# A change to a kernel

A Trainium2 kernel in raw Bass. Each change is traced through the code before it is run; then its result is given, and at the end why.

## The inputs

From the reference program:

~~~python
kernel_name = 'mk_cond_resid_d4_seqx_r4_9c0c0f'
~~~

The reference program's inputs, by name, type and shape:

~~~text
x: float32 [32, 64, 512]
itok_B_1_198: int32 [32]
itok_B_0_3: int32 [32]
itok_B_0_6: int32 [32]
itok_Bx257_0_4111: int32 [32, 257]
itok_B_37_3939: int32 [32]
L0_cond_weights: float32 [200, 64, 64]
L1_cond_W_base: float32 [512, 512]
L1_cond_Wt: float32 [512, 512]
L1_cond_A: float32 [4, 16, 512]
L1_cond_B_w: float32 [4, 512, 16]
L1_cond_Wp: float32 [512, 512]
L1_cond_scaling: float32 [4]
L2_cond_W: float32 [512, 512]
L2_cond_A: float32 [8, 16, 512]
L2_cond_Bm: float32 [8, 512, 16]
L2_cond_scalings: float32 [8]
L3_cond_Wq: float32 [512, 512]
L3_cond_Wk: float32 [256, 512]
L3_cond_Wv: float32 [256, 512]
L3_cond_Wo: float32 [512, 512]
L3_cond_q_norm_scale: float32 [64]
L3_cond_k_norm_scale: float32 [64]
L3_cond_k_blocks: float32 [4112, 4, 16, 64]
L3_cond_v_blocks: float32 [4112, 4, 16, 64]
~~~

## The kernel

This version passes the check below. Parts that the changes do not touch are left out, as marked.

~~~python
from contextlib import ExitStack
import numpy as np
import concourse.bass as bass
from concourse import mybir
F32 = mybir.dt.float32
F32R = mybir.dt.float32r
ARENA = 28160
I32 = mybir.dt.int32
U32 = mybir.dt.uint32
ALU = mybir.AluOpType
ACT = mybir.ActivationFunctionType
AX = mybir.AxisListType
NB, T, D, HD = 32, 64, 512, 64
NPAIR = 16
NG = 4
# ... lines 16 to 18 left out
RQ = 3
RS, RP, RT = 3, 4, 3
LT, LV, LO, LF = 3, 5, 10, 15
NSTEP = 128 + LF
LATE = 2
# ... lines 24 to 38 left out
NCF = _columns(CF, [("ident", 128), ("band", 320), ("iotac", 256), ("la", 160), ("lb", 160), ("iota16", 16),
# ... lines 40 to 53 left out
    def done(self, ins, s, *key):
        n = 1 if s in ("pe", "act", "dve", "pool") else 16
        self.count[s] = self.count.get(s, 0) + n
        ins.then_inc(self._sem(s), n)
        assert key not in self.new, key
        self.new[key] = (s, self.count[s])
    def need(self, eng, who, *key):
        s, v = self.known.get(key, ("pe", 0)) if self.known is not None else ("pe", 0)
        if self.known and key not in self.known:
            raise KeyError(key)
        if self.seen.get((who, s), 0) < v:
            self.seen[(who, s)] = v
            eng.wait_ge(self._sem(s), v)
class Ring:
    def __init__(self, banks):
        self.banks, self.n, self.readers, self.where = banks, 0, [()] * len(banks), {}
    def take(self, need, key, readers):
        i = self.n % len(self.banks)
        self.n += 1
        for r in self.readers[i]:
            need(*r)
        self.readers[i] = readers
        self.where[key] = self.banks[i]
        return self.banks[i]
def program(nc, book, X, W0, WB, WT, AT, BT, WP, W2, A2, V2D, WQKV, WO, KV, TBL, CFD, CID, FSD, SCR, out):
    ctx = ExitStack()
    with ctx:
        book.start(nc, ctx)
        def sb(name, shape, dt=F32):
            return ctx.enter_context(nc.sbuf_tensor(name, shape, dt))
        psum = [ctx.enter_context(nc.psum_tensor(f"ps{i}", [128, 512], F32)) for i in range(8)]
        cf = sb("cf", [128, NCF])
        ci = sb("ci", [128, NCI], I32)
        fs = sb("fs", [128, NFS])
        def c(name, p0=0, p1=128):
            a, b = CF[name]
            return cf[p0:p1, a:b]
# ... lines 91 to 94 left out
            a, b = FS[name]
            return fs[p0:p1, a:b]
        ident = c("ident")
        x3T = sb("x3T", [128, 4, 2048])
        sc = sb("sc", [128, 2, 512])
        tr_ = sb("tr_", [128, 2, 2, 32])
        KVo = sb("KVo", [128, RO, 4, 512])
        at = sb("at", [128, 4, 64])
        bt = sb("bt", [128, 4, 64])
        mk1 = sb("mk1", [64, 32])
        mk2 = sb("mk2", [128, 32])
        w0i = sb("w0i", [128, 16], I32)
        sq = sb("sq", [128, 512])
# ... lines 108 to 114 stand in the diff
        thr = sb("thr", [128, 32])
        nmx = sb("nmx", [128, 128])
        sm = sb("sm", [128, 128])
        rs = sb("rs", [128, 128])
        io = sb("io", [128, 2, 32], U32)
        iw = sb("iw", [128, 2, 32], U32)
        inw = sb("inw", [128, 16], U32)
        base = nc.sbuf_base
        sb("arena", [128, ARENA])
        def place(name, at_, shape, dt=F32):
            n = int(np.prod(shape[1:]))
            assert at_ + n <= ARENA, name
            return nc.alloc_sbuf_tensor_at(name, shape, dt, offset=base + 4 * at_)
        def halves(name, at_, shape):
            n = int(np.prod(shape[1:]))
            return place(name + "h", at_, shape, F32R), place(name + "l", at_ + n, shape, F32R)
        d1 = halves("d1", 0, [128, 4, 512])
        d2 = halves("d2", 4096, [128, 4, 512])
        x2T = halves("x2T", 8192, [128, 4, 512])
        x13 = halves("x13", 12288, [128, 4, 512])
        wkv = halves("wkv", 16384, [128, 4, 512])
        u1 = halves("u1", 20480, [128, 4, 64])
        u2 = halves("u2", 20992, [128, 4, 128])
        v1 = halves("v1", 22016, [64, 512])
        v2 = halves("v2", 23040, [128, 512])
# ... lines 140 to 147 stand in the diff
        Pp = place("Pp", 11712, [128, RP, 384])
        PT = place("PT", 13248, [128, RT, 384])
        Os = place("Os", 14400, [128, 2, 256])
        oTd = halves("oT", 14912, [128, 2, 2, 2, 128])
        Fo = place("Fo", 16960, [128, 2, 512])
        mask = place("mask", 17984, [128, 2, 320])
        KVn = place("KVn", 18624, [128, 4, 512])
        wo = halves("wo", 20672, [128, 4, 512])
        def slot(i):
            return KVo[:, i, :, :]
        xs = x3T[:, :, 1536:2048]
        wt = x3T[:, :, 1024:1536]
        wp = slot(0)
# ... lines 161 to 182 left out
        small = sb("small", [128, 160])
        ti = sb("ti", [128, 24], I32)
        blk = sb("blk", [32, 21], I32)
# ... lines 186 to 198 left out
        ones = sb("ones", [32, 128])
        VB = sb("VB", [32, 16])
        ringA = Ring(psum)
        ringS = Ring(psum[0:2])
        ringT = Ring(psum[2:6])
        ringO = Ring([psum[6]])
        ringF = Ring([psum[7]])
        block = ctx.enter_context(nc.Block())
        PAIRS = range(NPAIR)
        HEADS = [(b, g) for b in range(NB) for g in range(4)]
        @block.tensor
        def _(pe):
            def need(*key):
                book.need(pe, "pe", *key)
            def done(ins, *key):
                book.done(ins, "pe", *key)
# ... lines 215 to 222 left out
            def layer0(G):
                need("ld", "x", G)
                need("w0", G)
                for fc in range(4):
                    ps = ringA.take(need, ("x1", G, fc), [("x1c", G, fc)])
# ... lines 228 to 231 left out
            def factors():
                need("ld", "wt")
                need("ld", "at")
                ps = ringA.take(need, ("u1",), [("u1c",)])
# ... lines 236 to 240 left out
                need("ld", "wp")
                need("ld", "bt")
                ps = ringA.take(need, ("v1",), [("v1c",)])
# ... lines 244 to 246 left out
            def low(G, s, src, dense, u, z, v, M):
                pre = ("x1c", "x2c")[s - 1]
                R = slice(0, M)
                ps = ringA.take(need, (f"z{s}", G), [(f"z{s}c", G)])
# ... lines 251 to 256 left out
                for o in range(4):
                    C = slice(o * 128, o * 128 + 128)
                    ps = ringA.take(need, (f"x{s + 1}", G, o), [(f"x{s + 1}c", G, o), (f"x{s + 1}f", G, o)][:s])
# ... lines 260 to 265 left out
            def kv(p):
                G = p // 4
                C = slice((p % 4) * 128, (p % 4) * 128 + 128)
                ps = ringA.take(need, ("kv", p), [("kvv", p), ("ksq", p), ("ky", p)])
# ... lines 270 to 272 left out
                done(ins, "kv", p)
            def q(p, chunks=(0, 1, 2, 3)):
                if 0 in chunks:
                    (ringA if p < 3 else ringF).take(need, ("q", p), [("qsq", p), ("qy" if p < 3 else "qcopy", p)])
                ps = (ringA if p < 3 else ringF).where[("q", p)]
                for k in chunks:
                    need("x3f", p // 4, k)
                    ins = mm(ps[:, :], x3T[:, k, p * 128:(p + 1) * 128], wq[:, k, :], start=(k == 0), stop=(k == 3))
                if 3 in chunks:
                    done(ins, "q", p)
            def qt(p):
                need("qr", p)
                ps = ringT.take(need, ("qt", p), [("qtc", p)])
                for gp in range(2):
                    for h in range(2):
                        o = ps[:, gp * 256:(gp + 1) * 256].rearrange("p (b h t) -> p h b t", b=2, h=2)[:, h]
                        ins = tr(o, qr[:, p % 2, h * 256 + gp * 128:h * 256 + gp * 128 + 128], ident)
                done(ins, "qt", p)
            def index_old():
                need("rows")
                ps = ringA.take(need, ("io",), [("ioc",)])
# ... lines 294 to 296 left out
            def index_spread():
                need("E")
                ps0 = ringA.take(need, ("spA",), [("MA0",), ("MB0",)])
                mm(ps0[:, 0:320], ones[:, :], E[:, 0:10, :], start=True, stop=True)
                ps1 = ringA.take(need, ("spB",), [("MA1",), ("MB1",), ("CA",), ("CB",)])
                mm(ps1[:, 0:352], ones[:, :], E[:, 10:21, :], start=True, stop=True)
                ps = ringA.take(need, ("bw",), [("bwc",), ("bwd",)])
# ... lines 304 to 306 left out
            def index_kill():
# ... lines 308 to 311 left out
                ps = ringA.take(need, ("kill",), [("VA",), ("VB",)])
# ... lines 313 to 317 left out
            def index_win():
                for k in ("VA", "VB", "MA0", "MB0", "MA1", "MB1"):
                    need(k)
                ps = ringA.take(need, ("win",), [("w336",)])
# ... lines 322 to 325 left out
            def index_winT():
                need("wine")
                i32 = c("ident", 0, 32)[:, 0:32]
                ps = ringA.take(need, ("winT",), [("iwc",), ("inwc",), ("inwd",)])
                for j in range(2):
                    tr(ps[:, j * 32:(j + 1) * 32], wine[:, j * 128:(j + 1) * 128], i32)
                ins = tr(ps[0:64, 64:96], wine[:, 256:320], i32)
                done(ins, "winT")
            need("ld", "cf")
            layer0(0)
            factors()
            for G in range(NG):
                low(G, 1, x13, d1, u1, z1, v1, 64)
                if G == 2:
# ... lines 340 to 354 stand in the diff
                        index_kill()
                if G < NG - 1:
                    layer0(G + 1)
            def keys(b):
                p, h = b // 2, b % 2
                for c_ in range(2):
                    need("old", b, c_)
                    need("patch", b, c_)
                need("new", p)
                for gp in range(2):
                    ps = ringT.take(need, ("kt", b, gp), [("ktc", b, gp)])
                    for c_ in range(2):
                        tr(ps[:, c_ * 128:(c_ + 1) * 128], KVo[:, p % RO, h * 2 + c_, gp * 128:(gp + 1) * 128], ident)
# ... lines 368 to 370 left out
            def scores(n):
                b, g = HEADS[n]
                p, h, gp, g2 = b // 2, b % 2, g // 2, g % 2
                need("qtc", p)
                need("ktc", b, gp)
                ps = ringS.take(need, ("s", n), [("sp", n)])
                C = slice(gp * 256 + h * 128, gp * 256 + h * 128 + 128)
                ins = three(ps[:, 0:320], part(qTd, ALL, p % RQ, g2, C), part(ksd, ALL, b % 2, gp, ALL), True, True)
                done(ins, "s", n)
            def turn(n):
                b, g = HEADS[n]
                need("exp", n)
                ps = ringT.take(need, ("pt", n), [("ptc", n)])
                for c_ in range(2):
                    tr(ps[:, c_ * 128:(c_ + 1) * 128], Pp[:, n % RP, c_ * 128:(c_ + 1) * 128], ident)
                a = 256 - 64 * (b % 2)
                ins = tr(ps[:, 256:384], Pp[:, n % RP, a:a + 128], ident)
                done(ins, "pt", n)
            def values(n):
                b, g = HEADS[n]
                p, h = b // 2, b % 2
                if g == 0:
                    ringO.take(need, ("o", b), [("oc", b)])
                ps = ringO.where[("o", b)]
# ... lines 395 to 402 left out
            def turn_out(b):
                need("oc", b)
                ps = ringT.take(need, ("ot", b), [("otc", b)])
# ... lines 406 to 408 left out
            def final(p, k):
                if k == 0:
                    need("wo", 0)
                    need("wo", 1)
                    ps = ringF.take(need, ("f", p), [("fc", p)])
                    for j in range(4):
                        mm(ps[:, j * 128:(j + 1) * 128], x3T[:, j, p * 128:(p + 1) * 128], ident, is_transpose=True,
                           start=(j == 0), stop=False, skip_group_check=True)
                    need("otc", 2 * p)
                    need("otc", 2 * p + 1)
                ps = ringF.where[("f", p)]
                w = part(oTd, ALL, p % 2, k // 2, k % 2, ALL)
                x = part(wo, ALL, k, ALL)
                for i, j in ((1, 0), (0, 1), (0, 0)):
# ... lines 423 to 436 stand in the diff
                if 0 <= n - LT < 128:
                    turn(n - LT)
                if 0 <= n - LV < 128:
                    values(n - LV)
                if n % 8 == 5 and 2 <= n // 8 + 1 < NPAIR:
                    qt(n // 8 + 1)
                if n % 4 == 1 and n // 4 + 1 < NB:
# ... lines 444 to 450 stand in the diff
                    final(p, k)
        @block.scalar
        def _(act):
            def need(*key):
                book.need(act, "act", *key)
            def done(ins, *key):
                book.done(ins, "act", *key)
            def high(dst, src, *key):
                ins = nc.scalar.copy(dst, src)
                done(ins, *key)
            def x1c(G):
                if G >= 1:
                    need("kv", 4 * G - 1)
# ... lines 464 to 469 stand in the diff
            need("d1i")
            for k in range(4):
                high(d1[0][:, k, :], d1r[:, k, :], "d1h", k)
            for G in range(NG):
                for o in range(4):
                    need("x2", G, o)
                    high(x2T[0][:, o, :], ringA.where[("x2", G, o)][:, :], "x2h", G, o)
                    if G == 0 and o == 0:
                        need("d2i")
# ... lines 479 to 484 stand in the diff
                    if G == 0 and o == 0:
                        need("ld", "wkv")
                        for k in range(4):
                            high(wkv[0][:, k, :], wkr[:, k, :], "wkvh", k)
                if G == 0:
                    need("ang")
                    for n in range(2):
                        ins = nc.scalar.activation(sc[:, n, :], (sq, yy)[n][:, :], ACT.Sin)
                    done(ins, "sincos")
                    need("sincos")
                for p in range(4 * G, 4 * G + 4):
                    if p % 4 == LATE and G + 1 < NG:
                        x1c(G + 1)
                    need("kv", p)
                    if p >= 2:
                        need("ld", "n", p - 2)
# ... lines 501 to 518 stand in the diff
                if p >= RQ:
                    need("s", 8 * (p - RQ) + 7)
                for g2 in range(2):
                    a = slice(g2 * 64, g2 * 64 + 64)
                    ins = nc.scalar.copy(qTd[0][a, p % RQ, g2, :], ringT.where[("qt", p)][a, :])
                done(ins, "qth", p)
            def split_wo(i):
                need("ld", "wo", i)
                for k in range(2):
                    ins = nc.scalar.copy(wo[0][:, 2 * i + k, :], wor[:, k, :])
                done(ins, "woh", i)
            def kth(b, gp):
                need("kt", b, gp)
                if b >= 2:
# ... lines 533 to 546 stand in the diff
                    need("f", p)
                    if p >= 2:
                        need("ld", "out", p - 2)
                    done(nc.scalar.copy(Fo[:, p % 2, :], ringF.where[("f", p)][:, :]), "fc", p)
                m = n - 1
                if 0 <= m < 128:
                    need("sp", m)
                    need("pzero")
                    if m >= RP:
                        need("pt", m - RP)
                    done(nc.scalar.activation(Pp[:, m % RP, 0:320], Sp[:, m % RS, :], ACT.Exp, bias=nmx[:, m:m + 1],
                                              scale=-1.0, accum_out=sm[:, m:m + 1]), "exp", m)
                m = n - LT
                if 0 <= m < 128 and m % 2 == 0:
                    need("pt", m)
# ... lines 562 to 576 stand in the diff
                    if b >= 4:
                        need("f", b // 2 - 2)
                    for gp in range(2):
                        ins = nc.scalar.copy(oTd[0][:, (b // 2) % 2, gp, :, (b % 2) * 64:(b % 2) * 64 + 64],
                                             ringT.where[("ot", b)][:, gp * 128:(gp + 1) * 128].rearrange(
                                                 "p (h t) -> p h t", h=2))
                    done(ins, "oth", b)
        @block.vector
        def _(dve):
            def need(*key):
                book.need(dve, "dve", *key)
            def done(ins, *key):
                book.done(ins, "dve", *key)
                return key
# ... lines 591 to 602 left out
            need("ld", "ci")
# ... lines 604 to 611 left out
            need("ld", "cf")
            need("ld", "fs")
# ... lines 614 to 619 left out
            def blockdiag(G):
                need("ld", "stage", G)
# ... lines 622 to 632 left out
            def x1l(G):
                for fc in range(4):
                    need("x1h", G, fc)
                    low_half(x13, (ALL, fc, ALL), ringA.where[("x1", G, fc)][:, :], "x1c", G, fc)
            def with_identity(nm, raw):
                need("ld", nm)
# ... lines 639 to 657 left out
            done(v.tensor_tensor(u[1], ringA.where[("u1",)][:, 0:256], u[0], ALU.subtract), "u1c")
            lows("d1", d1, d1r)
            need("v1")
            step(v.tensor_scalar(t1[0:64, :], ringA.where[("v1",)][0:64, :], f("s1", 0, 64), None, ALU.mult), "v1s")
            step(v.tensor_copy(v1[0][:, :], t1[0:64, :]), "v1h")
            done(v.tensor_tensor(v1[1][:, :], t1[0:64, :], v1[0][:, :], ALU.subtract), "v1c")
            def cache_rows():
                need("ld", "blk")
# ... lines 666 to 682 left out
            def match():
                need("bw")
                v.tensor_copy(bwA, ringA.where[("bw",)][:, 0:1])
                done(v.tensor_copy(bwB, ringA.where[("bw",)][0:32, 8:9]), "bwc")
                need("bwc")
                book.new[("bwd",)] = book.new[("bwc",)]
                a, b_ = ringA.where[("spA",)], ringA.where[("spB",)]
# ... lines 690 to 695 left out
            def survive():
                need("kill")
                ps = ringA.where[("kill",)]
# ... lines 699 to 710 left out
            def indices():
                need("winT")
                ps = ringA.where[("winT",)]
                done(v.tensor_copy(iw[:, :, :].rearrange("p a b -> p (a b)"), ps[:, 0:64]), "iwc")
                pr = ps[0:64, 64:96].rearrange("p (a b) -> p b a", b=2)
                done(v.tensor_copy(inw[0:64, :], pr[:, 0, :]), "inwc")
                done(v.tensor_copy(inw[64:128, :], pr[:, 1, :]), "inwd")
            def zc(G, s, z, mk, M):
                need(f"z{s}", G)
                need("v1c")
                need("mk1")
                need("mk2")
                step(v.tensor_tensor(t1[0:M, :].rearrange("p (b t) -> p b t", b=8),
                                     ringA.where[(f"z{s}", G)][0:M, :].rearrange("p (b t) -> p b t", b=8),
                                     mk[0:M, 8 * G:8 * G + 8].unsqueeze(2).to_broadcast([M, 8, 64]), ALU.mult), f"z{s}m", G)
                step(v.tensor_copy(z[0][0:M, :], t1[0:M, :]), f"z{s}h", G)
                done(v.tensor_tensor(z[1][0:M, :], t1[0:M, :], z[0][0:M, :], ALU.subtract), f"z{s}c", G)
# ... lines 728 to 734 stand in the diff
                    need(k0 + "sq", p)
                    step(v.tensor_reduce(r, sq[:, 0:w].rearrange("p (h d) -> p h d", d=64), AX.X, ALU.add), k0 + "ss", p)
                    done(v.tensor_scalar(r, r, 64e-6, None, ALU.add), k0 + "s1", p)
                if 1 in parts:
                    o = 0 if k0 == "q" else 2
                    for i in range(2):
                        v.tensor_tensor(tr_[:, i, :, :], sc[:, 1 - i, 32 * p:32 * p + 32].unsqueeze(1).to_broadcast([128, 2, 32]),
                                        gg[:, o + i, :, :], ALU.mult)
                    if k0 == "k" or p < 3:
                        need(k0 + "root", p)
                        step(v.reciprocal(r, r), k0 + "s2", p)
                    else:
                        need("qroot", p)
                    if k0 == "q" and p >= 3:
                        need("qcopy", p)
                    done(v.tensor_tensor(yy[:, 0:w].rearrange("p (h d) -> p h d", d=64),
                                         (yy if k0 == "q" and p >= 3 else ringA.where[(kind, p)])[:, 0:w].rearrange(
                                             "p (h d) -> p h d", d=64),
                                         r.unsqueeze(2).to_broadcast([128, nh, 64]), ALU.mult), k0 + "y", p)
                if 2 in parts:
                    need(k0 + "y", p)
                    v.tensor_tensor(t1[:, 0:w].rearrange("p (h a d) -> p h a d", a=2, d=32), y,
                                    a.unsqueeze(1).to_broadcast([128, nh, 2, 32]), ALU.mult)
                    t2v = t2[:, 0:w].rearrange("p (h a d) -> p h a d", a=2, d=32)
                    for a_ in range(2):
                        ins = v.tensor_tensor(t2v[:, :, a_, :], y[:, :, 1 - a_, :],
                                              b_[:, a_, :].unsqueeze(1).to_broadcast([128, nh, 32]), ALU.mult)
                    done(ins, k0 + "sum", p)
                if 3 in parts:
                    need(k0 + "sum", p)
                    if k0 == "q" and p >= 2:
                        need("qt", p - 2)
                    done(v.tensor_tensor(dst, t1[:, 0:w], t2[:, 0:w], ALU.add), {"k": "kr", "q": "qr"}[k0], p)
            def rope_q(p, *parts):
                rope("q", p, 8, qr[:, p % 2, :], parts)
            def angles():
# ... lines 771 to 778 left out
                for i, (dst, off) in enumerate(((sq[:, :], 0.0), (yy[:, :], 0.25))):
# ... lines 780 to 792 left out
            for G in range(NG):
                if G == 0:
# ... lines 795 to 797 left out
                    need("ld", "v2")
                    need("ld", "u2")
# ... lines 800 to 806 left out
                for o in range(4):
                    need("x2h", G, o)
                    low_half(x2T, (ALL, o, ALL), ringA.where[("x2", G, o)][:, :], "x2c", G, o)
# ... lines 810 to 813 left out
                if G == 1:
                    blockdiag(3)
                if G == 3:
                    indices()
                zc(G, 2, z2, mk2, 128)
                go(chain, 99)
                if G == 0:
                    chain = angles()
                if G == 1:
                    chain = writers()
                if G == 2:
                    need("win")
                    step(v.tensor_copy(w336, ringA.where[("win",)][0:32, 0:336]), "w336")
# ... lines 827 to 832 stand in the diff
                        lows("wkv", wkv, wkr)
                if G < 2:
                    go(chain, 99)
                if G == 1:
                    need("io")
# ... lines 838 to 866 stand in the diff
            def qtl(p):
                need("qth", p)
                for g2 in range(2):
                    a = slice(g2 * 64, g2 * 64 + 64)
                    ins = v.tensor_tensor(qTd[1][a, p % RQ, g2, :], ringT.where[("qt", p)][a, :], qTd[0][a, p % RQ, g2, :],
                                          ALU.subtract)
                done(ins, "qtc", p)
            def lows_wo(i):
                need("woh", i)
                for k in range(2):
                    ins = v.tensor_tensor(wo[1][:, 2 * i + k, :], wor[:, k, :], wo[0][:, 2 * i + k, :], ALU.subtract)
                done(ins, "wo", i)
# ... lines 879 to 893 stand in the diff
                    need("s", n)
                    need("mask", b)
                    need("mask0")
                    if n >= RS:
                        need("exp", n - RS)
                    done(v.tensor_tensor_reduce(Sp[:, n % RS, :], ringS.where[("s", n)][:, 0:320], mask[:, b % 2, :],
                                                -0.0625, 3.0e38, ALU.add, ALU.min, nmx[:, n:n + 1]), "sp", n)
                m = n - LT
                if 0 <= m < 128 and m % 2 == 1:
                    need("pt", m)
                    if m >= RT:
                        need("pv", m - RT)
                    done(v.tensor_copy(PT[:, m % RT, :], ringT.where[("pt", m)][:, 0:384]), "ptc", m)
                m = n - LV
                if 0 <= m < 128 and m % 4 == 3:
                    b = m // 4
                    need("exp", m)
                    step(v.reciprocal(rs[:, 4 * b:4 * b + 4], sm[:, 4 * b:4 * b + 4]), "rs", b)
                    need("pv", m)
                    if b >= 2:
                        need("ot", b - 2)
                    done(v.tensor_tensor(Os[:, b % 2, :].rearrange("p (g d) -> p g d", g=4),
                                         ringO.where[("o", b)][:, 0:256].rearrange("p (g d) -> p g d", g=4),
                                         rs[:, 4 * b:4 * b + 4].unsqueeze(2).to_broadcast([128, 4, 64]), ALU.mult), "oc", b)
                if n % 8 == 5 and 2 <= n // 8 + 1 < NPAIR:
                    qtl(n // 8 + 1)
                if n % 4 == 1 and n // 4 + 1 < NB:
# ... lines 921 to 930 stand in the diff
                    need("oth", b)
                    for gp in range(2):
                        ix = (ALL, (b // 2) % 2, gp, ALL, slice((b % 2) * 64, (b % 2) * 64 + 64))
                        ins = v.tensor_tensor(oTd[1][ix], ringT.where[("ot", b)][:, gp * 128:(gp + 1) * 128].rearrange(
                            "p (h t) -> p h t", h=2), oTd[0][ix], ALU.subtract)
                    done(ins, "otc", b)
        @block.gpsimd
        def _(pool):
            def need(*key):
                book.need(pool, "pool", *key)
            off = bass.IndirectOffsetOnAxis
            def rsqrt(p):
                need("qs1", p)
                r, y, a = ss[:, 1, :], nw[:, 0, :], nw[:, 1, :]
                g = nc.gpsimd
                def step(ins, *key):
                    book.done(ins, "pool", *key)
                    need(*key)
                step(g.tensor_scalar(y.bitcast(I32), r.bitcast(I32), -0.5, float(0x5F3759DF), ALU.mult, ALU.add), "nw", p)
                for i in range(3):
# ... lines 951 to 953 left out
                    if i < 2:
                        step(g.tensor_tensor(y, y, a, ALU.mult), "nw", p, i, 5)
                    else:
                        book.done(g.tensor_tensor(r, y, a, ALU.mult), "pool", "qroot", p)
            need("w0i")
            for G in range(4):
                for p in range(4 * G, 4 * G + 4):
                    ins = nc.gpsimd.indirect_dma_start(stage(G)[:, p % 4, :], None, W0[:, :],
                                                       off(ap=w0i[:, p:p + 1].bitcast(U32), axis=0))
                    book.done(ins, f"g_w{G}", "stage", p)
                book.new[("ld", "stage", G)] = book.new[("stage", 4 * G + 3)]
                if G == 0:
                    need("ti")
# ... lines 967 to 972 stand in the diff
                for h in range(2):
                    for c_ in range(2):
                        b = 2 * p + h
                        ins = nc.gpsimd.indirect_dma_start(KVo[:, p % RO, h * 2 + c_, :], None, KV[:, :],
                                                           off(ap=io[:, c_, b:b + 1], axis=0))
                        book.done(ins, f"g_o{(p % RO)}_{h}{c_}", "old", b, c_)
            need("ioc")
            need("wkv")
            for p in range(RO):
                if p == 1:
                    need("winT")
                    need("x1", 3, 3)
                    need("u2c")
# ... lines 986 to 991 stand in the diff
                need("ld", "n", p)
            for p in PAIRS:
                if p >= RO:
                    old(p)
                ins = nc.gpsimd.indirect_dma_start(KVn[:, p % 4, :], None, SCR[:, :], off(ap=inw[:, p:p + 1], axis=0))
                book.done(ins, f"g_n{p % 4}", "new", p)
                for h in range(2):
                    for c_ in range(2):
                        b = 2 * p + h
                        need("old", b, c_)
                        ins = nc.gpsimd.indirect_dma_start(KVo[:, p % RO, h * 2 + c_, :], None, SCR[:, :],
                                                           off(ap=iw[:, c_, b:b + 1], axis=0),
                                                           bounds_check=2047, oob_is_err=False)
                        book.done(ins, f"g_p{p % 4}_{h}{c_}", "patch", b, c_)
                if p >= RO:
                    rsqrt(p - 1)
            rsqrt(NPAIR - 1)
        @block.sync
        def _(sp):
            def need(*key):
                book.need(sp, "sp", *key)
            def load(dst, src, *key):
                book.done(nc.sync.dma_start(dst, src), "d_" + "_".join(map(str, key)), "ld", *key)
            load(ci[:, :], CID[:, :], "ci")
            load(cf[:, :], CFD[:, :], "cf")
            load(fs[:, :], FSD[:, :], "fs")
            load(xs, X[:, 0, :, :], "x", 0)
            need("ld", "stage", 0)
            load(wt, WT[:, :, :], "wt")
            load(at[:, :, :], AT[:, :, :], "at")
            load(wp, WP[:, :, :], "wp")
            load(bt[:, :, :], BT[:, :, :], "bt")
            load(d1r, WB[:, :, :], "d1")
            load(u2r, A2[:, :, :], "u2")
            load(v2r, V2D[:, :], "v2")
            load(d2r, W2[:, :, :], "d2")
            load(wq[:, :, :], WQKV[:, :, 0:512], "wq")
            need("v1")
            load(wkr, WQKV[:, :, 512:1024], "wkv")
            for G in range(NG):
# ... lines 1032 to 1042 stand in the diff
                need("fc", p)
                load(out[p * 128:(p + 1) * 128, :], Fo[:, p % 2, :], "out", p)
            for p in PAIRS:
                need("ld", "out", p)
def _constants():
    cf = np.zeros((128, NCF), np.float32)
    ci = np.zeros((128, 2), np.int32)
    p = np.arange(128)
    def put(name, a):
        lo, hi = CF[name]
        cf[:a.shape[0], lo:hi] = a.reshape(a.shape[0], hi - lo)
    put("ident", np.eye(128, dtype=np.float32))
    t, s = (p % 64)[:, None], np.arange(320)[None, :]
    put("band", np.where((s > t) & (s <= t + 256), 0.0, -1e30))
# ... lines 1057 to 1074 left out
def _layout(i):
    a = {k: np.asarray(v) for k, v in i.items()}
    cf, cc = _constants()
    cond, i1, i2, kv = (a[k].astype(np.int32) for k in ("itok_B_1_198", "itok_B_0_3", "itok_B_0_6", "itok_B_37_3939"))
# ... lines 1079 to 1085 left out
    put("kvtok", by_pair(kv))
    put("idx1", i1[None, :])
    put("idx2", i2[None, :])
    put("kvall", kv[None, :])
    put("kvw", np.tile(kv, 4)[:, None])
# ... lines 1091 to 1104 left out
    wo = a["L3_cond_Wo"].T.reshape(2, 2, 2, 64, 512).transpose(0, 2, 1, 3, 4).reshape(512, 512)
# ... lines 1106 to 1108 left out
    return {
# ... lines 1110 to 1120 left out
        "WO": rows(wo),
# ... lines 1122 to 1127 left out
def _build(make, arrays):
    known = None
    for _ in range(2):
# ... lines 1131 to 1136 left out
        book = Book(known)
        program(nc, book, **args)
        known = book.new
# ... lines 1140 to 1147 left out
~~~

## The check

Each version is built for the chip and then run in the instruction-level simulator with its race detector on. The run must end, and the outputs must be finite and agree with the reference within bounds. A version can fail by a data race, a semaphore race, a deadlock, NaN or inf, wrong values, a read of memory that it has not written, or a refusal by the build. The simulator fills memory that was never written with NaN and refuses most reads of bytes that still belong to an earlier tile.

## Change 1, to the kernel above

~~~diff
--- before.py
+++ after.py
@@ -108,7 +108,7 @@
         yy = sb("yy", [128, 512])
         t1 = sb("t1", [128, 512])
         t2 = sb("t2", [128, 512])
-        ss = sb("ss", [128, 2, 8])
+        ss = sb("ss", [128, 3, 8])
         nw = sb("nw", [128, 2, 8])
         gg = sb("gg", [128, 4, 2, 32])
         nt = sb("nt", [128, 2, 512])
@@ -140,8 +140,8 @@
         z1 = halves("z1", 24064, [64, 512])
         z2 = halves("z2", 25088, [128, 512])
         wq = place("wq", 26112, [128, 4, 512])
-        qTd = halves("qT", 0, [128, RQ, 2, 512])
-        qr = place("qr", 6144, [128, 2, 512])
+        qTd = halves("qT", 1024, [128, RQ, 2, 512])
+        qr = place("qr", 0, [128, 2, 512])
         wor = place("wor", 7168, [128, 2, 512])
         ksd = halves("ks", 8192, [128, 2, 2, 320])
         Sp = place("Sp", 10752, [128, RS, 320])
@@ -340,15 +340,15 @@
                     index_win()
                 if G == 3:
                     index_winT()
+                    need("ld", "wq")
+                    q(0)
+                    q(1)
                 low(G, 2, x2T, d2, u2, z2, v2, 128)
                 if G == 0:
                     need("wkv")
                 if G == 1:
                     index_old()
                     index_spread()
-                if G == NG - 1:
-                    need("ld", "wq")
-                    q(0)
                 for p in range(4 * G, 4 * G + 4):
                     kv(p)
                     if p == 5:
@@ -423,14 +423,13 @@
                     ins = mm(ps[:, :], w[i], x[j], start=False, stop=(k == 3 and i == j), skip_group_check=True)
                 if k == 3:
                     done(ins, "f", p)
-            q(1)
             q(2)
-            for r in ringA.readers[0:8]:
-                for k in r:
-                    need(*k)
+            for ring in (ringS, ringT, ringO, ringF):
+                ring.readers = [ringA.readers[psum.index(bank)] for bank in ring.banks]
             qt(0)
+            qt(1)
+            q(3)
             keys(0)
-            qt(1)
             for n in range(NSTEP):
                 if n < 128:
                     scores(n)
@@ -444,7 +443,7 @@
                     keys(n // 4 + 1)
                 if n >= LO and (n - LO) % 4 == 0 and (n - LO) // 4 < NB:
                     turn_out((n - LO) // 4)
-                if n % 8 in (3, 4, 5) and 3 <= n // 8 + 2 < NPAIR:
+                if n % 8 in (3, 4, 5) and 4 <= n // 8 + 2 < NPAIR:
                     q(n // 8 + 2, ((0,), (1,), (2, 3))[n % 8 - 3])
                 p, k = divmod(n - LF, 8)
                 if 0 <= p < NPAIR and k < 4:
@@ -464,6 +463,19 @@
                 for fc in range(4):
                     need("x1", G, fc)
                     high(x13[0][:, fc, :], ringA.where[("x1", G, fc)][:, :], "x1h", G, fc)
+            def qsquare(p):
+                need("q", p)
+                need("kss", 15 if p >= 2 else 11)
+                if p >= 1:
+                    need("qss", p - 1)
+                done(nc.scalar.square(sq[:, :], (ringA if p < 3 else ringF).where[("q", p)][:, :]), "qsq", p)
+                if p >= 3:
+                    need("qsum", p - 1)
+                    done(nc.scalar.copy(yy[:, :], ringF.where[("q", p)][:, :]), "qcopy", p)
+            def qroot(p):
+                qsquare(p)
+                need("qs1", p)
+                done(nc.scalar.sqrt(ss[:, 1, :], ss[:, 1, :]), "qroot", p)
             x1c(0)
             need("u1")
             high(u1[0][:, :, :].rearrange("p a b -> p (a b)"), ringA.where[("u1",)][:, 0:256], "u1h")
@@ -479,6 +491,8 @@
                         for k in range(4):
                             high(d2[0][:, k, :], d2r[:, k, :], "d2h", k)
                 for o in range(4):
+                    if G == 3 and o < 2:
+                        qroot(o)
                     need("x3", G, o)
                     high(x13[0][:, o, :], ringA.where[("x3", G, o)][:, :], "x3h", G, o)
                     done(nc.scalar.copy(x3T[:, o, G * 512:(G + 1) * 512], ringA.where[("x3", G, o)][:, :]), "x3f", G, o)
@@ -501,18 +515,12 @@
                     done(nc.scalar.copy(nt[:, p % 2, 256:512], ringA.where[("kv", p)][:, 256:512]), "kvv", p)
                     if p >= 1:
                         need("kss", p - 1)
+                    if p == 12:
+                        need("qss", 1)
                     done(nc.scalar.square(sq[:, 0:256], ringA.where[("kv", p)][:, 0:256]), "ksq", p)
                     need("ks1", p)
-                    done(nc.scalar.sqrt(ss[:, 0, 0:4], ss[:, 0, 0:4]), "kroot", p)
-            def qsquare(p):
-                need("q", p)
-                need("kss", 15)
-                if p >= 1:
-                    need("qss", p - 1)
-                done(nc.scalar.square(sq[:, :], (ringA if p < 3 else ringF).where[("q", p)][:, :]), "qsq", p)
-                if p >= 3:
-                    need("qsum", p - 1)
-                    done(nc.scalar.copy(yy[:, :], ringF.where[("q", p)][:, :]), "qcopy", p)
+                    kr = ss[:, 2 * (p % 2), 0:4]
+                    done(nc.scalar.sqrt(kr, kr), "kroot", p)
             def qtc(p):
                 need("qt", p)
                 need("qzero")
@@ -533,14 +541,13 @@
                     need("s", 4 * (b - 2) + 1 + 2 * gp)
                 done(nc.scalar.copy(ksd[0][:, b % 2, gp, :], ringT.where[("kt", b, gp)][:, 0:320]), "kth", b, gp)
             need("kv", 15)
-            for p in range(3):
-                qsquare(p)
-                need("qs1", p)
-                done(nc.scalar.sqrt(ss[:, 1, :], ss[:, 1, :]), "qroot", p)
+            qroot(2)
             qtc(0)
+            qtc(1)
+            split_wo(0)
+            qsquare(3)
             kth(0, 0)
             kth(0, 1)
-            qtc(1)
             for n in range(NSTEP + 1):
                 p, k = divmod(n - LF, 8)
                 if 0 <= p < NPAIR and k == 4:
@@ -562,15 +569,15 @@
                     if m >= RT:
                         need("pv", m - RT)
                     done(nc.scalar.copy(PT[:, m % RT, :], ringT.where[("pt", m)][:, 0:384]), "ptc", m)
-                if n % 8 == 6 and 3 <= n // 8 + 2 < NPAIR:
+                if n % 8 == 6 and 4 <= n // 8 + 2 < NPAIR:
                     qsquare(n // 8 + 2)
                 if n % 8 == 5 and 2 <= n // 8 + 1 < NPAIR:
                     qtc(n // 8 + 1)
                 if n % 4 == 1 and n // 4 + 1 < NB:
                     kth(n // 4 + 1, 0)
                     kth(n // 4 + 1, 1)
-                if n in (4, 6):
-                    split_wo(n // 2 - 2)
+                if n == 4:
+                    split_wo(1)
                 if n >= LO and (n - LO) % 4 == 0 and (n - LO) // 4 < NB:
                     b = (n - LO) // 4
                     need("ot", b)
@@ -728,7 +735,7 @@
             def rope(kind, p, nh, dst, parts=(0, 1, 2, 3)):
                 w = nh * 64
                 k0 = kind[0]
-                r = ss[:, 0 if k0 == "k" else 1, 0:nh]
+                r = ss[:, 2 * (p % 2) if k0 == "k" else 1, 0:nh]
                 y = yy[:, 0:w].rearrange("p (h a d) -> p h a d", a=2, d=32)
                 a, b_ = tr_[:, 0, :, :], tr_[:, 1, :, :]
                 if 0 in parts:
@@ -827,6 +834,8 @@
                     chain = winners()
                 for o in range(4):
                     go(chain, 5)
+                    if G == 3 and o < 2:
+                        rope_q(o, 0, 1, 2, 3)
                     need("x3f", G, o)
                     low_half(x13, (ALL, o, ALL), ringA.where[("x3", G, o)][:, :], "x3c", G, o)
                     if G == 0 and o == 0:
@@ -838,29 +847,26 @@
                     done(v.tensor_copy(io[:, :, :].rearrange("p a b -> p (a b)"), ringA.where[("io",)][:, 0:64]), "ioc")
                     match()
                 need("sincos")
+                def rope_k(p, *parts):
+                    if 3 in parts and p >= 2:
+                        need("ld", "n", p - 2)
+                    rope("kv", p, 4, nt[:, p % 2, 0:256], parts)
+                early = G + 1 < NG
+                rope_k(4 * G, 0)
                 for p in range(4 * G, 4 * G + 4):
-                    if p % 4 == LATE and G + 1 < NG:
+                    if p % 4 == LATE and early:
                         x1l(G + 1)
                         zc(G + 1, 1, z1, mk1, 64)
                         if G == 0:
                             blockdiag(2)
                         if G == 1:
                             survive()
-                    if p >= 2:
-                        need("ld", "n", p - 2)
-                    rope("kv", p, 4, nt[:, p % 2, 0:256])
+                        rope_k(p, 0)
+                    rope_k(p, 1)
+                    if p % 4 < 3 and not (p % 4 == LATE - 1 and early):
+                        rope_k(p + 1, 0)
+                    rope_k(p, 2, 3)
                     go(chain, 1)
-            need("x3", 3, 3)
-            for i in range(2):
-                ins = v.memset(qTd[i][:, :, :, :].bitcast(F32), 0.0)
-            done(ins, "qzero")
-            need("kv", 15)
-            for r in range(RP):
-                ins = v.memset(Pp[:, r, 320:384], 0.0)
-            done(ins, "pzero")
-            for r in range(2):
-                ins = v.tensor_copy(mask[:, r, 256:320], c("band")[:, 256:320])
-            done(ins, "mask0")
             def ktl(b, gp):
                 need("kth", b, gp)
                 low_half(ksd, (ALL, b % 2, gp, ALL), ringT.where[("kt", b, gp)][:, 0:320], "ktc", b, gp)
@@ -879,15 +885,16 @@
             def maskb(b):
                 done(v.scalar_tensor_tensor(mask[:, b % 2, 0:256], c("iotac"), thr[:, b:b + 1], c("band")[:, 0:256],
                                             ALU.add, ALU.min), "mask", b)
-            rope_q(0, 0, 1, 2, 3)
-            rope_q(1, 0, 1, 2, 3)
+            need("kv", 15)
             maskb(0)
-            rope_q(2, 0, 1)
+            rope_q(2, 0, 1, 2)
             qtl(0)
+            qtl(1)
+            rope_q(2, 3)
+            lows_wo(0)
+            rope_q(3, 0)
             ktl(0, 0)
             ktl(0, 1)
-            rope_q(2, 2, 3)
-            qtl(1)
             for n in range(NSTEP):
                 if n < 128:
                     b = n // 4
@@ -921,10 +928,10 @@
                     ktl(n // 4 + 1, 0)
                     ktl(n // 4 + 1, 1)
                     maskb(n // 4 + 1)
-                if n in (4, 6):
-                    lows_wo(n // 2 - 2)
+                if n == 4:
+                    lows_wo(1)
                 p, k = divmod(n + 9, 8)
-                if 3 <= p < NPAIR and k in (0, 3, 4, 5):
+                if 3 <= p < NPAIR and k in (0, 3, 4, 5) and (p, k) != (3, 0):
                     rope_q(p, {0: 0, 3: 1, 4: 2, 5: 3}[k])
                 if n >= LO and (n - LO) % 4 == 0 and (n - LO) // 4 < NB:
                     b = (n - LO) // 4
@@ -967,6 +974,18 @@
                     ins = nc.gpsimd.indirect_dma_start(blk[:, :], None, TBL[:, :],
                                                        off(ap=ti[0:32, 2:3].bitcast(U32), axis=0))
                     book.done(ins, "g_blk", "ld", "blk")
+            def zero():
+                need("x3", 3, 3)
+                for i in range(2):
+                    ins = nc.gpsimd.memset(qTd[i][:, :, :, :].bitcast(F32), 0.0)
+                book.done(ins, "pool", "qzero")
+                need("kv", 15)
+                for r in range(RP):
+                    ins = nc.gpsimd.memset(Pp[:, r, 320:384], 0.0)
+                book.done(ins, "pool", "pzero")
+                for r in range(2):
+                    ins = nc.gpsimd.tensor_copy(mask[:, r, 256:320], c("band")[:, 256:320])
+                book.done(ins, "pool", "mask0")
             def old(p):
                 if p >= RO:
                     need("pv", 8 * (p - RO) + 7)
@@ -986,6 +1005,7 @@
                     need("v2c")
                 old(p)
             need("iwc")
+            zero()
             need("inwc")
             need("inwd")
             for p in PAIRS:
@@ -1032,11 +1052,13 @@
                 if G + 1 < NG:
                     need("x1", G, 3)
                     load(xs, X[:, G + 1, :, :], "x", G + 1)
+                if G == 3:
+                    need("x3", 3, 3)
+                    load(wor[:, :, :], WO[:, 0:2, :], "wo", 0)
                 for p in range(4 * G, 4 * G + 4):
                     need("kr", p)
                     need("kvv", p)
                     load(SCR[p * 128:(p + 1) * 128, :], nt[:, p % 2, :], "n", p)
-            load(wor[:, :, :], WO[:, 0:2, :], "wo", 0)
             need("wo", 0)
             load(wor[:, :, :], WO[:, 2:4, :], "wo", 1)
             for p in PAIRS:
~~~

### Trace

1. Hunks in order.
 - `ss` grows from 2 to 3 rows, 32 bytes more per partition.
 - `qTd` moves from arena 0 to 1024; `qr` moves from 6144 to 0.
 - PE: `q(0)` and `q(1)` move before `low(3, 2)`. The blanket wait becomes inherited `readers`. `qt(1)` and `q(3)` precede `keys(0)`, and the in-loop `q` starts at 4.
 - ACT: `qsquare` and `qroot` are defined earlier, with `qroot(0)` and `qroot(1)` inside G=3. `ksq` 12 waits for `qss` 1. K roots alternate rows of `ss`. The prologue is reordered.
 - DVE: K rope is split into parts 0, 1 and 2-3. `rope_q(0)` and `rope_q(1)` run in G=3. The memsets leave, and the prologue is reordered.
 - Pool: `zero()` now makes `qzero`, `pzero` and `mask0`.
 - SP: the `wo` 0 load moves into G=3 after `x3` (3,3).

2. Arena, in floats. `qr` is 0..1024. `qTd` has 3·2·512 = 3072 per half, so high is 1024..4096 and low is 4096..7168. `wor` is 7168..8192. None overlap. Underneath lie d1 (0..4096) and d2 (4096..8192).
 Does `rope_q(0)` write `qr` while PE reads d1? It waits on `qsq` 0, which waits on `q` 0. PE issues that after `low(3, 1)`, the last reader of d1, and the Trainium skill on TensorE says matmuls complete in program order. Closed.
 d2 is read until `x3` (3,3). `qTd` is first written by `zero()` after `need("x3", 3, 3)`, and `wor` is loaded behind the same wait.

3. PSUM numbering of `ringA`. Takes: layer0 16, u1/v1 2, `low` 40, `kv` 16, index 7, q 3, making 84. The tail is z1(3) 66, x2 67-70, winT 71, q0 72 (bank 0), q1 73 (bank 1), z2 74 (2), x3(3,0..3) 75-78 (banks 3,4,5,6), kv12 79 (7), kv13 80 (0), kv14 81 (1), kv15 82 (2), q2 83 (3).
 q0 waits on the readers of take 64, an x1 bank of G=3, already consumed for `low(3, 1)`. q1 is the same with take 65. kv13 waits for `qsq` 0 and `qy` 0, and kv14 for those of 1. Both were produced at o=0 and o=1, before DVE or ACT reach K of pair 12.

4. Inherited readers. `ringT` gets banks 2..5, so `qt(0)` waits on kv15's three readers, `qt(1)` on `qsq` 2 and `qy` 2, and `keys(0)` on x3(3,1) and x3(3,2). `ringF` gets kv12's readers for `q(3)`. `ringS` gets kv13 and kv14; `ringO` gets x3(3,3). `ringA` is not taken again, so its readers are final. Every first take still waits for its own bank. The lookup `psum.index(bank)` finds the same objects, because the rings were built from slices of `psum`.

5. Can the prologue deadlock?
 - PE: q2, qt0, qt1, q3, keys0.
 - ACT: qroot2, qtc0, qtc1, split_wo0, qsquare3, kth.
 - DVE: maskb0, rope_q(2,0/1/2), qtl0, qtl1, rope_q(2,3), lows_wo0, rope_q(3,0), ktl.
 
 `qroot(2)` needs `qs1` 2, which is DVE part 0. `qt(1)` needs `qy` 2, issued before `qtl(0)`. `qsquare(3)` needs `qss` 2 and `qsum` 2, both before `qtl(0)`. `rope_q(2, 3)` needs `qt` 0. `split_wo(0)` needs a load that depends only on `x3` (3,3). `keys(0)` needs Pool's patches, which need `zero()` and the `n` stores. No cycle.

6. G=3 with ACT and DVE interleaved. ACT at o=0: `need("q", 0)`, square, wait `qs1`, sqrt. DVE at o=0 waits `qsq`, gives `qs1`, waits `qroot`. DVE reaches this after `zc(3, 2)`, which needs `z2`. PE issues z2 after q0 and q1, and those need only `wq` and `x3f` of group 0. The handshake closes, and o=1 repeats it with `qss` 0.
 `sq`: square 0 waits `kss` 11; `ksq` 12 waits `qss` 1; square 2 waits `kss` 15. Each overwrite follows its reader.

7. K rope split. With `early`, calls for G=0 are (0,0); (0,1),(1,0),(0,2-3); (1,1),(1,2-3); then x1l/zc,(2,0),(2,1),(3,0),(2,2-3); (3,1),(3,2-3). Each part occurs once. For G=3: (12,0); (12,1),(13,0),(12,2-3); and so on, with (15,0) inside trip 14. Each once as well.
 Is a value overwritten between parts? Part 0 of p+1 touches `sq` and the other `ss` row: even p uses row 0, odd p row 2, q row 1. `tr_`, `yy`, `t1` and `t2` of p are untouched. Row reuse at p+2 follows DVE's own wait on `ky` p.
 Does part 0 of p+1 wait on something later? `ksq` p+1 is behind ACT's wait for `ld n` p-1, whose `kr` p-1 was done in the previous trip, and behind `kss` p, already done. For p=5, `rope_k(5, 0)` needs kv5, which PE issues before `index_kill`. For p=6, the x1 work keeps its old place before part 0. The wait for `ld n` p-2 sits in part 3, where `nt` is written; ACT has its own.

8. Pool `zero()`. SBUF memsets and a copy are legal there; PSUM is not involved. Is an unsignalled first memset complete when the last one increments? The Trainium skill on GPSIMD says an instruction completes only when all eight cores have, and each core moves to the next after its share. No memset reads another's output, so the cross-core stale read warned of does not arise.
 `cf` is read after kv15, and PE waited on `("ld", "cf")` first. Pp columns 320:384 and mask columns 256:320 overlie x2T, x13 and wkv, whose last reader is kv15; they are written after `need("kv", 15)`. Consumers: `qtc` waits `qzero`, Exp waits `pzero`, and the DVE score step waits `mask0`. DVE's `maskb(0)` now follows its own `need("kv", 15)` and writes other columns.
 Could Pool's wait on kv15 block kv15? Earlier stages, `old` and `ioc` work are issued before it. Later patches and `rsqrt` serve only the main loop.

9. `wo`: `wor` is loaded for half 0, split by ACT, subtracted by DVE, then SP waits `("wo", 0)` before half 1. `wo` high half 0 is 20672..21696 and low half 0 is 22720..23744, over u1/u2 and v1/v2, all dead at kv15, for which both engines waited. `split_wo(1)` and `lows_wo(1)` at n=4 precede `final` at n=15. On SP the `n` stores 12..15 are issued before the wait on `("wo", 0)`.

10. Main loop for q3. `q(3)` holds bank 7, and `final(0, 0)` at n=15 takes `ringF` after `qsq` 3 and `qcopy` 3. `rope_q(3, 0)` is excluded at n=15 and done in the prologue. Parts 1, 2, 3 come at n=18, 19, 20, and `qt(3)` at n=21. `yy` filled in the prologue has no writer until part 1 of q3. `rsqrt(3)` runs on Pool after `qs1` 3. `ss` row 1 is next written by `rope_q(4, 0)` at n=23. `q(4)` runs at n=19..21 and `qsquare(4)` at n=22, after `qsum` 3 from n=19.

11. No fault appears in the printed lines. Aliases defined in left-out lines would have to share d1's space while d1 is live, so the new `qr` place adds no visible hazard. The riskiest new access is `qr` written over d1 during G=3, closed by `need("q", p)` behind `low(3, 1)`; next is the bank handover, closed by the copied `readers`. The forecast is a pass.

Verdict before the run: it passes the check (chance of passing: 88 in 100).

### Result

The version passed the check.

## Why change 1 passed

A near version failed with a data race:

~~~text
RaceCondition: Single-core race (core 0)
WRITE(Pp_79) without proper synchronization with prior op READ(x13h_55) which is DVE instruction #340, but this WRITE is only synchronized with DVE instructions through #329.
Prior Instruction I-5016 : DVE TensorTensor wait:S[s_act]>=110 out=[dt.float32r@x13l_56_set:[[2048, 128], [1, 512]]] in=[dt.float32@ps3_set:[[512, 128], [1, 512]], dt.float32r@x13h_55_set:[[2048, 128], [1, 512]]] op=AluOpType.subtract  update:S[s_dve]++1
Current Instruction I-6251 :  PL Memset out=[dt.float32@Pp_79_set+704:[[1536, 128], [1, 64]]] mode=Const constant=0 
~~~

From that version to this one:

~~~diff
--- before.py
+++ after.py
@@ -980,8 +980,8 @@
                     ins = nc.gpsimd.memset(qTd[i][:, :, :, :].bitcast(F32), 0.0)
                 book.done(ins, "pool", "qzero")
+                need("kv", 15)
                 for r in range(RP):
                     ins = nc.gpsimd.memset(Pp[:, r, 320:384], 0.0)
                 book.done(ins, "pool", "pzero")
-                need("kv", 15)
                 for r in range(2):
                     ins = nc.gpsimd.tensor_copy(mask[:, r, 256:320], c("band")[:, 256:320])
~~~

The easiest place to break is Pool's new `zero()`, which overwrites live arena space. `Pp` starts at 11712, so row 1, columns 320:384, is 12416..12480. That lies inside `x13h` (12288..14336), chunk 0. The message's `Pp_79_set+704` is the same row, since 384+320 = 704.

DVE still reads that chunk in `low_half(x13, (ALL, o, ALL), ...)` after the x3 matmuls. `need("x3", 3, 3)` does not cover that read. In the near version the memset stood behind this wait and Pool's earlier ones such as `need("iwc")`, and its ordering with DVE ended at #329, while the reader is #340. The output `x13l` and the `ps3` input fit the "x3c" of group 3, o=0 (likely).

The one differing line, `need("kv", 15)` before the `Pp` loop, adds the order. K of group 3 consumes both halves of x13, so kv 15 comes after them. PE's own waits in `kv` are left out, but kv 14 reuses q 1's bank and so waits for `("qy", 1)`, which DVE produces after its o=0 subtract.

The deciding rule comes from the message: a write must be synchronised with the earlier read of the same bytes. The layout comes from the code. Ordering on the chip was not run.

The trace in hindsight. The forecast was right. Step 8 decided it: it names the `need("kv", 15)` guard, though it never names DVE's read of `x13h`, the actual racing reader.

False in step 8: "whose last reader is kv15". For x2T it is `low(3, 2)`, ending at x3 (3,3); `Pp` row 0 (12032..12096) lies there. Also "serve only the main loop": pair 0's patches feed `keys(0)`, which precedes the loop.

False in step 5: "depends only on `x3` (3,3)". SP also passes `need("kr", 11)` first.

False in step 6: "need only `wq` and `x3f`". The bank takes also wait for x1c (3,2) and (3,3), as step 3 implies.

Steps 2 and 11 leave hidden aliases open; the pass settles them for the simulator only.

To carry over. When memsets over reused SBUF move to another engine, list every engine that still reads the old bytes, including the one making low halves, and check that the wait before each memset covers that read.
